# A change to a kernel

A Trainium2 kernel in raw Bass for eight cores. Each change is traced through the code before it is run; then its result is given, and at the end why.

## The inputs

From the reference program:

~~~python
kernel_name = 'mk_sandwich_d1_jaxref_1024_4cd6b0'
def setup_inputs(seed: int = 0):
    np.random.seed(seed)
    _w = jnp.asarray
    def _L0_attn_setup():
        import jax, jax.numpy as jnp
        import numpy as np
        B, N, QD = (4, 4096, 1024)
        HEADS, DIM_HEAD = (8, 64)
        HID = HEADS * DIM_HEAD
        SCALE = DIM_HEAD ** (-0.5)
        key = jax.random.key(seed)
        ks = jax.random.split(key, 6)
        s_in = 1.0 / np.sqrt(QD)
        s_h = 1.0 / np.sqrt(HID)
        return {'x': jax.random.normal(ks[0], (B, N, QD), dtype=jnp.float32), 'Wq': jax.random.uniform(ks[1], (QD, HID), jnp.float32, -s_in, s_in), 'Wk': jax.random.uniform(ks[2], (QD, HID), jnp.float32, -s_in, s_in), 'Wv': jax.random.uniform(ks[3], (QD, HID), jnp.float32, -s_in, s_in), 'Wo': jax.random.uniform(ks[4], (HID, QD), jnp.float32, -s_h, s_h), 'bo': jax.random.uniform(ks[5], (QD,), jnp.float32, -s_h, s_h)}
    _L0_attn_in = _L0_attn_setup()
    def _L0_ffn_setup():
        import jax, jax.numpy as jnp
        import numpy as np
        TOP_K = 2
        key = jax.random.key(seed)
        ks = jax.random.split(key, 8)
        B, S, D = (2, 2048, 1024)
        N_r, N_s = (16, 2)
        u = jax.random.normal(ks[0], (B, S, D), dtype=jnp.float32)
        centroids = jax.random.normal(ks[1], (N_r, D), dtype=jnp.float32)
        expert_biases = jnp.zeros((N_r,), dtype=jnp.float32)
        Wr = jax.random.normal(ks[2], (N_r, D, D), dtype=jnp.float32) * (1.0 / np.sqrt(D))
        br = jax.random.normal(ks[3], (N_r, D), dtype=jnp.float32) * 0.01
        Ws = jax.random.normal(ks[4], (N_s, D, D), dtype=jnp.float32) * (1.0 / np.sqrt(D))
        bs = jax.random.normal(ks[5], (N_s, D), dtype=jnp.float32) * 0.01
        return {'u': u, 'centroids': centroids, 'expert_biases': expert_biases, 'Wr': Wr, 'br': br, 'Ws': Ws, 'bs': bs}
    _L0_ffn_in = _L0_ffn_setup()
    _d = {
        "L0_attn_x": _L0_attn_in["x"],
        "L0_attn_Wq": _L0_attn_in["Wq"],
        "L0_attn_Wk": _L0_attn_in["Wk"],
        "L0_attn_Wv": _L0_attn_in["Wv"],
        "L0_attn_Wo": _L0_attn_in["Wo"],
        "L0_attn_bo": _L0_attn_in["bo"],
        "L0_ffn_centroids": _L0_ffn_in["centroids"],
        "L0_ffn_expert_biases": _L0_ffn_in["expert_biases"],
        "L0_ffn_Wr": _L0_ffn_in["Wr"],
        "L0_ffn_br": _L0_ffn_in["br"],
        "L0_ffn_Ws": _L0_ffn_in["Ws"],
        "L0_ffn_bs": _L0_ffn_in["bs"],
    }
    _x0 = _d["L0_attn_x"]
    _d["L0_attn_x"] = jax.random.normal(jax.random.fold_in(jax.random.key(seed), 1), (8, 4096, 1024), dtype=_x0.dtype)
    del _x0
    return _d
~~~

## The kernel

This version passes the check below. Parts that the changes do not touch are left out, as marked.

~~~python
from contextlib import contextmanager
import numpy as np
import ml_dtypes
import concourse.bass as bass
import concourse.mybir as mybir
from concourse.bass_utils import run_bass_kernel_spmd
F32 = mybir.dt.float32
BF16 = mybir.dt.bfloat16
U32 = mybir.dt.uint32
I32 = mybir.dt.int32
AF = mybir.ActivationFunctionType
ALU = mybir.AluOpType
AX = mybir.AxisListType
N_CORES = 8
NTOK = 4096
D = 1024
P = 128
NT = NTOK // P
NG = NT // 4
# ... lines 20 to 23 left out
NE = 16
NSH = 2
EPS = 1e-5
CAP = NTOK // P
NSLOT = 2 * NTOK // P + NE - 1
# ... lines 29 to 34 stand in the diff
class Queues:
    def __init__(self):
        self.lists = {k: [] for k in "PVAGS"}
        self.count = {}
        self.token = {}
# ... lines 40 to 42 left out
    def own(self, eng, fn):
        self.lists[eng].append((fn, None, 0))
    def put(self, eng, key, fn, chan=None, n=1):
        chan, step = (chan, 16 * n) if chan else (eng, 1)
        self.count[chan] = self.count.get(chan, 0) + step
        assert key not in self.token, key
        self.token[key] = (chan, self.count[chan])
        self.lists[eng].append((fn, chan, step))
    def wait(self, e, *key):
        chan, value = self.token[key]
        mark = (self.now, chan)
        if self.seen.get(mark, 0) < value:
            self.seen[mark] = value
            e.wait_ge(self.sem[chan], value)
    def emit(self, eng, e):
        self.now = eng
        for fn, chan, step in self.lists[eng]:
            done = fn(e)
            if chan is None:
                continue
            if chan != eng:
                for one in done:
                    one.then_inc(self.sem[chan], 16)
            else:
                if done is not None:
                    done.then_inc(self.sem[chan], 1)
@contextmanager
def from_table(nc, e, prefix, tab, row, cols):
    first = nc.next_id()
    regs = [e.alloc_register(f"row{row}_{c}_{first}") for c, _ in cols]
    for reg, (c, _) in zip(regs, cols):
# ... lines 74 to 82 left out
        e.free_register(bass.RegisterHandle(name=tmp.name, engine=tmp.engine))
def build_nc():
# ... lines 85 to 105 left out
    xd = internal("xd", [NE * NTOK, D], BF16)
    yr = internal("yr", [NSLOT * P, D], F32)
    gtd = internal("gtd", [NE + NSH, NTOK], BF16)
    size = 212736
    base, _ = nc.bump_sbuf(size, "left", align_bytes=128)
# ... lines 111 to 114 left out
    WB = 131072
# ... lines 116 to 126 left out
    upper = sq[:, P:2 * P]
    ones = sq[:, 2 * P:3 * P]
    rows3 = sq[:, 3 * P:4 * P]
    ct = const("ct", [P, 8 * NE], BF16)
    ebr = const("ebr", [P, NE], F32)
    cst = const("cst", [P, 80], F32)
    iota16 = cst[:, 0:16]
    ebase = cst[:, 16:32]
# ... lines 135 to 140 left out
    pos = const("pos", [P, 2 * NT], U32)
    gate = const("gate", [P, 2 * NT], F32)
# ... lines 143 to 146 left out
    eall = const("eall", [P, 2 * NT], F32)
# ... lines 148 to 165 left out
    s4 = const("s4", [P, 64], F32)
    mx = const("mx", [P, 32], F32)
    mi = const("mi", [P, 32], U32)
    d4 = const("d4", [P, 68], F32)
    e4 = const("e4", [P, 68], F32)
    mf = const("mf", [P, 8], F32)
    oh = [const(f"oh{i}", [P, 64], F32) for i in range(2)]
    Mc = const("Mc", [P, 80], BF16)
    M4 = const("M4", [P, 64], BF16)
    rt1 = const("rt1", [P, 64], F32)
    rt2 = const("rt2", [P, 64], F32)
    Gb = const("Gb", [P, 64], BF16)
    assert cur[0] - RO >= 2 * D
    sm4 = const("sm4", [P, 4], F32)
    posf = const("posf", [P, 8], F32)
    TM = (cur[0] + 127) // 128 * 128
# ... lines 182 to 208 left out
    ub = [at(f"ub{i}", [P, D], BF16, (WB + 16384 if i < 8 else TM + 4096 - 16384) + i * 2048) for i in range(NU)]
    uT = [at(f"uT{i}", [P, D], BF16, TM + i * 2048) for i in range(2)]
    gts = at("gts", [NE, 512], BF16, TM + 16384)
# ... lines 212 to 218 left out
    rr = [at(f"rr{i}", [P, D], F32, WB + (i * 4096 if i < 4 else 32768)) for i in range(5)]
    zo = [at(f"zo{i}", [P, D], F32, WB + 36864 + i * 4096) for i in range(2)]
    uT2 = [at(f"uT2_{i}", [P, D], BF16, WB + 45056 + i * 2048) for i in range(2)]
    gtx = [at(f"gtx{i}", [NE + NSH, NTOK // 4], BF16, V8 + i * 2048) for i in range(2)]
    acc = [at(f"acc{i}", [P, D], F32, TM + i * 4096) for i in range(3)]
    ub2 = [at(f"ub2_{i}", [P, D], BF16, (TM + 12288 if i < 2 else V8) + i * 2048) for i in range(4)]
    brx = at("brx", [NE + NSH, D], BF16, RO)
    assert TM + 17408 <= size, (TM, size)
    PA = nc.alloc_psum_tensor
    pa = [PA(f"pa{i}", [P, 1024], F32) for i in range(2)]
    pm = [pa[0][:, 0:512], pa[0][:, 512:1024], pa[1][:, 0:512], pa[1][:, 512:1024]]
    pT = [PA(f"pT{i}", [P, 1024], BF16) for i in range(2)]
    pkf = PA("pkf", [P, 1024], F32)
    pK = [pkf[:, i * 512:(i + 1) * 512].bitcast(BF16) for i in range(2)]
    psr = pkf[:, 0:512]
    prk = pkf[:, 512:1024]
    last_row = []
    Q = Queues()
    put, wait = Q.put, Q.wait
    class Ring:
        def __init__(self, n):
            self.n, self.users, self.rel = n, {}, []
        def take(self, key, release):
            k = len(self.rel)
            prev = self.rel[k - self.n] if k >= self.n else None
            self.rel.append(release)
            self.users[key] = (k % self.n, prev)
        def bank(self, key):
            return self.users[key][0]
        def free(self, e, key):
            prev = self.users[key][1]
            if prev is not None:
                wait(e, *prev)
    rT = Ring(2)
    rM = Ring(4)
    def setup():
        put("S", ("sq",), lambda e: [e.dma_start(out=sq[:], in_=sq_in[:])], "d_sq")
        for t in range(8):
            X(t)
        def v0(e):
            e.memset(epsc[:], EPS)
            e.memset(ones16[:], 1.0)
            e.memset(Mc[:], 0.0)
            return e.memset(ctx[:], 0.0)
        put("V", ("set",), v0)
        put("G", ("wk",), lambda e: (wait(e, "X", 0), [e.dma_start(out=wkb[:], in_=wk[:])])[-1], "d_wk")
        put("G", ("wv",), lambda e: (wait(e, "X", 3), [e.dma_start(out=wvb[:], in_=wv[:])])[-1], "d_wv")
        put("G", ("wq",), lambda e: (wait(e, "wk"), [e.dma_start(out=wqb[:], in_=wq[:])])[-1], "d_wq")
    def tables_in(g):
        if g == 1:
            put("S", ("bof",), lambda e: [e.dma_start(out=bof[:], in_=bo[:])], "d_bof")
            put("S", ("cst",), lambda e: [e.dma_start(out=cst[:], in_=cst_in[:])], "d_cst")
            put("S", ("ebr",), lambda e: [e.dma_start(out=ebr[:], in_=ebi[:])], "d_ebr")
            put("G", ("ct",), lambda e: [e.dma_start(out=ct[:], in_=cen[:])], "d_ct")
# ... lines 273 to 277 left out
    def X(t):
        def f(e):
            if t >= RES + 4:
                wait(e, "H", t - 4)
            if t >= 8:
                wait(e, "X", t - 8)
            if t == 4:
                wait(e, "wk")
            return [e.dma_start(out=xt(t)[:], in_=xin[t * P:(t + 1) * P, :])]
        put("S", ("X", t), f, f"d_x{t % 8}")
    def ST(t):
        g, i = divmod(t, 4)
        def f(e):
            wait(e, "X", t)
            if g >= 2:
                wait(e, "RS", g - 2)
            b = bn[t % 2]
            e.bn_stats(b[:, 0:6], xt(t)[:, 0:512])
            e.bn_stats(b[:, 6:12], xt(t)[:, 512:1024])
            e.drain()
            return e.bn_aggr(ag[g % 2][:, 2 * i:2 * i + 2], b[:, 0:12])
# ... lines 299 to 313 left out
        def f(e):
            wait(e, "RS", g)
            if t >= 2:
                wait(e, "TH", t - 2)
            return e.tensor_scalar(hb[t % 2][:], xt(t)[:], ag[g % 2][:, 2 * i:2 * i + 1],
                                   rs[g % 2][:, i:i + 1], ALU.subtract, ALU.mult)
        put("V", ("H", t), f)
    def TH(t):
        key = ("TH", t)
# ... lines 323 to 335 left out
        def f(e):
            wait(e, "TH", t)
            if g >= 2:
                wait(e, "Q", 4 * (g - 2) + 3)
            o = hT[g % 2][:].rearrange("p (k n) -> p k n", k=8)[:, :, i * P:(i + 1) * P]
            return e.copy(o, pT[rT.bank(("TH", t))][:].rearrange("p (k n) -> p k n", k=8))
        put("A", ("EH", t), f)
    def K(g, c):
        key = ("K", g, c)
# ... lines 345 to 369 left out
        def f(e):
            wait(e, "KM", g, c)
            if g >= 1:
                wait(e, "TK", g - 1, c)
            if g >= 2:
                wait(e, "EU", g - 2)
            return e.activation(ekT[c][:], pm[rM.bank(("K", g, c))], AF.Exp, bias=nmk[g % 2][:, c:c + 1],
                                accum_out=sgk[g % 2][:, c:c + 1])
        put("A", ("KE", g, c), f)
    def TK(g, c):
        def f(e):
            wait(e, "KE", g, c)
            if g >= 1:
                wait(e, "EK", g - 1, 1)
            for i in range(4):
                m = e.transpose(pK[i // 2][:, (i % 2) * 512 + c * P:(i % 2) * 512 + (c + 1) * P],
                                ekT[c][:, i * P:(i + 1) * P], eye)
            return m
        put("P", ("TK", g, c), f)
    def EK(g, h):
        def f(e):
            wait(e, "TK", g, 3)
            if g >= 1:
                wait(e, "E", g - 1)
            return e.copy(ek[h][:], pK[h])
# ... lines 395 to 397 left out
        key = ("V", t)
# ... lines 399 to 410 left out
        def f(e):
            wait(e, "V", t)
            if t >= 4:
                wait(e, "E", t // 4 - 1)
            return e.copy(vb[t % 4][:], pm[rM.bank(("V", t))])
        put("A", ("EV", t), f)
    def E(g):
        key = ("E", g)
# ... lines 419 to 433 left out
        def f(e):
            wait(e, "DK", g)
            wait(e, "EU", g - 1)
            return e.activation(alk[:], dmk[:], AF.Exp)
# ... lines 438 to 463 left out
        key = ("Q", t)
        rM.take(key, ("QS", t))
        def f(e):
            if g == 0:
                wait(e, "wq")
            rM.free(e, key)
            for k in range(8):
                m = e.matmul(pm[rM.bank(key)], hT[g % 2][:, k * 512 + i * P:k * 512 + (i + 1) * P],
                             wqb[:, k * HID:(k + 1) * HID], start=(k == 0), stop=(k == 7))
            return m
# ... lines 474 to 479 left out
        def f(e):
            wait(e, "Q", t)
            if t >= 2:
                wait(e, "QE", t - 2)
            b = pm[rM.bank(("Q", t))]
            e.tensor_reduce(nqm[t % 2][:].rearrange("p (h o) -> p h o", o=1), heads(b), AX.X, ALU.max, negate=True)
            e.drain()
            return e.tensor_tensor(heads(qs[t % 2][:]), heads(b), over(nqm[t % 2][:]), ALU.add)
        put("V", ("QS", t), f)
    def QE(t):
        def f(e):
            wait(e, "QS", t)
            if t >= 2:
                wait(e, "QN", t - 2)
            return e.activation(qe[t % 2][:], qs[t % 2][:], AF.Exp)
        put("A", ("QE", t), f)
    def QR(t):
        def f(e):
            wait(e, "QE", t)
            if t >= 2:
                wait(e, "QN", t - 2)
            e.tensor_reduce(qsm[t % 2][:].rearrange("p (h o) -> p h o", o=1), heads(qe[t % 2][:]), AX.X, ALU.add)
            e.drain()
            return e.reciprocal(rq[t % 2][:], qsm[t % 2][:])
        put("V", ("QR", t), f)
    def QN(t):
        def f(e):
            wait(e, "QR", t)
            if t >= 2:
                wait(e, "TQ", t - 2)
            return e.tensor_tensor(heads(qn[t % 2][:]), heads(qe[t % 2][:]), over(rq[t % 2][:]), ALU.mult)
        put("G", ("QN", t), f)
    def TQ(t):
        key = ("TQ", t)
        rT.take(key, ("EQ", t))
        def f(e):
            wait(e, "QN", t)
            rT.free(e, key)
            for c in range(4):
                m = e.transpose(pT[rT.bank(key)][:, c * P:(c + 1) * P], qn[t % 2][:, c * P:(c + 1) * P], eye)
            return m
        put("P", key, f)
    def EQ(t):
        def f(e):
            wait(e, "TQ", t)
            return e.copy(qT[t][:], pT[rT.bank(("TQ", t))][:, 0:512])
# ... lines 526 to 549 left out
        def f(e):
            if q >= 4:
                wait(e, "PS", q - 4)
            return [e.dma_start(out=stg[q % 4][:], in_=wr[n][:, c])]
# ... lines 554 to 556 left out
        def f(e):
            wait(e, "PL", q)
            return [e.dma_start(out=wbf[n][:, c], in_=stg[q % 4][:])]
# ... lines 560 to 707 left out
    def WO():
        def wo_f(e):
            wait(e, "K", NG - 1, 3)
            return [e.dma_start(out=wob[:], in_=wo[:])]
        put("G", ("wo",), wo_f, "d_wo")
    def TC():
        key = ("TC",)
        rT.take(key, ("EC",))
        def tc(e):
            wait(e, "EU", NG - 1)
# ... lines 718 to 722 left out
        put("V", ("EC",), lambda e: (wait(e, "TC"), e.tensor_copy(ctxT[:], pT[rT.bank(key)][:, 0:512]))[-1])
# ... lines 724 to 765 left out
    def X2(t):
        def f(e):
            wait(e, "Q", NT - 1)
            if t >= RES + 12:
                wait(e, "WSO", NG - 1)
            if t >= RES + 14:
                for q in range(4 * len(PRE) - 4, 4 * len(PRE)):
                    wait(e, "PS", q)
            return [e.dma_start(out=xh[t][:], in_=xin[t * P:(t + 1) * P, :])]
# ... lines 775 to 792 left out
    def S1(t):
        def f(e):
# ... lines 795 to 798 left out
            e.bn_stats(b[:, 0:6], pa[t % 2][:, 0:512])
            e.bn_stats(b[:, 6:12], pa[t % 2][:, 512:1024])
            e.drain()
            return e.bn_aggr(ag[t % 2][:, 0:2], b[:, 0:12])
        put("V", ("S1", t), f)
    def R1(t):
        def f(e):
            wait(e, "S1", t)
            if t >= 2:
                wait(e, "Y", t - 2)
            e.activation(lv[t % 2][:, 0:1], ag[t % 2][:, 1:2], AF.Ln, bias=epsc[:])
            e.drain()
            return e.activation(rs[t % 2][:, 0:1], lv[t % 2][:, 0:1], AF.Exp, scale=-0.5)
        put("A", ("R1", t), f)
    def Y(t):
        def f(e):
# ... lines 815 to 817 left out
            e.tensor_tensor(cA[:, t:t + 1], ag[t % 2][:, 0:1], rs[t % 2][:, 0:1], ALU.mult)
            e.scalar_tensor_tensor(xh[t][:], pa[t % 2][:], rs[t % 2][:, 0:1], xh[t][:], ALU.mult, ALU.add,
                                   accum_out=sml[t % 2][:, 0:1])
            e.drain()
            return e.tensor_scalar(nm2[:, t:t + 1], sml[t % 2][:, 0:1], -1.0 / D, None, ALU.mult)
        put("V", ("Y", t), f)
    def un(t):
        return ub[(t - NT + NU) % NU]
    def SQ(t):
# ... lines 827 to 833 stand in the diff
            e.activation(sml[t % 2][:, 2:3], sml[t % 2][:, 1:2], AF.Ln, bias=epsc[:], scale=1.0 / D)
            e.drain()
            m = e.activation(rs2[:, t:t + 1], sml[t % 2][:, 2:3], AF.Exp, scale=-0.5)
            if t % 2:
# ... lines 838 to 841 left out
    def U(t):
        def f(e):
            wait(e, "SQ", t)
            if t % 2:
                return e.tensor_scalar(un(t)[:], xh[t][:], nm2[:, t:t + 1], rs2[:, t:t + 1], ALU.add, ALU.mult)
            e.drain()
            return e.activation(un(t)[:], xh[t][:], AF.Identity, bias=nr2[:, t:t + 1], scale=rs2[:, t:t + 1])
        put("V" if t % 2 else "A", ("U", t), f)
    def TU(t):
        key = ("TU", t)
        rT.take(key, ("EU2", t))
        def f(e):
            wait(e, "U", t)
            rT.free(e, key)
            for k in range(8):
                m = e.transpose(pT[rT.bank(key)][:, k * P:(k + 1) * P], un(t)[:, k * P:(k + 1) * P], eye)
            return m
        put("P", key, f)
    def EU2(t):
        def f(e):
            wait(e, "TU", t)
            if t >= 2:
# ... lines 864 to 906 stand in the diff
        def f(e):
# ... lines 908 to 964 stand in the diff
        rT.take(key, ("EG", b))
# ... lines 966 to 1016 stand in the diff
                W(s + 1)
            if 0 <= s - 3 < NT:
# ... lines 1019 to 1035 stand in the diff
                R1(s)
                Y(s)
            if 0 <= s - 1 < NT:
# ... lines 1039 to 1048 stand in the diff
            if 24 + q < 4 * len(PRE):
                if odd:
                    PS(24 + q)
                else:
                    PL(24 + q)
# ... lines 1054 to 1056 left out
    def ZZ():
        def zz(e):
            wait(e, "W", 17)
            return e.memset(zero[:], 0.0)
# ... lines 1061 to 1068 stand in the diff
        S = s4[:, 32:48]
        A = s4[:, 48:64]
        B = d4[:, 0:16]
        off = d4[:, 16:32]
        tmp = d4[:, 32:48]
        sc = [mx[:, i:i + 1] for i in range(24)]
        big = xsT[0][:].bitcast(F32)
        tf = at("tf", [P, 8], F32, TM + 15488)
# ... lines 1077 to 1083 stand in the diff
            e.tensor_tensor(big.rearrange("p (a c) -> p a c", a=16),
                            n16.rearrange("p (a o) -> p a o", o=1).to_broadcast([P, 16, 32]),
                            thr32.rearrange("p (o c) -> p o c", o=1).to_broadcast([P, 16, 32]), ALU.is_gt)
            e.tensor_scalar(A, n16, pcol, None, ALU.add)
            dr()
            e.tensor_reduce(T.rearrange("p (a o) -> p a o", o=1), big.rearrange("p (a c) -> p a c", a=16), AX.X, ALU.add)
            e.tensor_tensor(tmp, A, ebase, ALU.add)
            dr()
            e.scalar_tensor_tensor(B, T, float(P), A, ALU.mult, ALU.is_le)
            dr()
            e.scalar_tensor_tensor(tmp, B, float(2 * NE * NTOK), tmp, ALU.mult, ALU.add)
# ... lines 1095 to 1097 left out
        def tb(e):
            wait(e, "ZX")
            dr = e.drain
            e.tensor_tensor_scan(S, ones16[:], T, 0.0, ALU.mult, ALU.add)
            dr()
            e.tensor_scalar(sc[21], S[:, 15:16], -1.0, pcol, ALU.add, ALU.min)
            e.tensor_scalar(sc[22], S[:, 15:16], -1.0, pcol, ALU.add, ALU.is_ge)
            dr()
            e.tensor_tensor(S, S, T, ALU.subtract)
            e.tensor_scalar(sc[18], sc[22], -3.0, 3.0, ALU.mult, ALU.add)
            e.tensor_scalar(sc[23], sc[21], -1.0, None, ALU.add)
# ... lines 1109 to 1111 left out
            e.tensor_scalar(tmp, iota16, -float(NTOK), None, ALU.mult)
            dr()
            e.reduce_sum(sc[0], A, axis=AX.X)
            e.reduce_sum(sc[1], B, axis=AX.X)
            e.scalar_tensor_tensor(off, S, float(P), tmp, ALU.mult, ALU.add)
            dr()
            e.tensor_tensor(tmp, A, S, ALU.mult)
            dr()
            e.reduce_max(sc[2], tmp, axis=AX.X)
            e.tensor_scalar(sc[3], sc[0], -1.0, None, ALU.add)
            e.tensor_tensor(sc[5], sc[0], sc[1], ALU.subtract)
            dr()
            e.tensor_tensor(sc[4], sc[21], sc[2], ALU.subtract)
            e.tensor_tensor(sc[6], sc[5], sc[22], ALU.mult)
            e.tensor_scalar(sc[7], sc[0], 15.0, None, ALU.is_le)
            e.tensor_scalar(sc[16], sc[0], 1.0, 16.0, ALU.add, ALU.min)
            dr()
            e.tensor_scalar(tf[:, 5:6], sc[3], float(CAP), sc[4], ALU.mult, ALU.add)
            e.tensor_tensor(sc[14], sc[6], sc[7], ALU.mult)
            e.tensor_tensor(tf[:, 1:2], sc[6], sc[0], ALU.mult)
# ... lines 1132 to 1134 left out
            e.reduce_sum(sc[10], A[:, 0:5], axis=AX.X)
            e.reduce_sum(sc[11], B[:, 0:5], axis=AX.X)
            e.tensor_tensor(sc[19], sc[14], sc[16], ALU.mult)
            dr()
            e.tensor_scalar(sc[12], sc[10], -3.0, sc[3], ALU.mult, ALU.add)
            e.tensor_scalar(tf[:, 3:4], sc[11], -3.0, sc[16], ALU.mult, ALU.add)
            e.tensor_scalar(sc[20], sc[19], PRE[-1] + 0.5, None, ALU.is_le)
            dr()
            e.scalar_tensor_tensor(sc[20], sc[19], NE - 0.5, sc[20], ALU.is_ge, ALU.add)
            dr()
            e.tensor_scalar(tf[:, 0:1], sc[12], sc[18], 3.0, ALU.add, ALU.min)
            e.tensor_tensor(tf[:, 4:5], sc[20], sc[19], ALU.mult)
            dr()
            e.tensor_tensor(tf[:, 2:3], sc[19], tf[:, 4:5], ALU.subtract)
# ... lines 1149 to 1161 stand in the diff
                out=xd[:], out_offset=bass.IndirectOffsetOnAxis(ap=zidx[:, n:n + 1], axis=0),
                in_=zero[:], in_offset=None, bounds_check=last_row[0], oob_is_err=False)]
        put("G", ("ZF", n), f, f"d_zf{n % 8}")
    def YP(n):
# ... lines 1166 to 1173 stand in the diff
                e.tensor_scalar(rt1[:], eall[:], float(c), off[:, c:c + 1], ALU.is_equal, ALU.mult)
                e.drain()
                m = e.tensor_tensor(yf[:], yf[:], rt1[:], ALU.add)
                e.drain()
            return m if n < 3 else e.tensor_copy(ypos[:], yf[:])
        put("V", ("YP", n), f)
    def LD0(n):
        def f(e):
# ... lines 1182 to 1188 stand in the diff
                for k in range(NE - 8, NE):
                    wait(e, "ZF", k)
            if n:
                for q in range(4 * n - 4, 4 * n):
# ... lines 1193 to 1195 left out
        put("G", ("LD0", n), f, f"d_v{n}" if n else "d_w0", 4)
    def loads_until(n):
        kind = [m for m in range(NE + 1) if (m in PRE or m == NE) == (n in PRE or n == NE)]
        return sum(m <= n and m % 3 == n % 3 for m in kind)
    def fetch(e, b, src, chan, part):
        for h in part:
            e.dma_start(out=wfull[:, b * WSZ + h * QTR:b * WSZ + (h + 1) * QTR],
                        in_=src[:, h * QTR:(h + 1) * QTR]).then_inc(Q.sem[f"{chan}{b}"], 16)
    def by_buffer(e, buf, one):
        with e.If_eq(buf, 0):
            one(0)
        with e.Else():
            with e.If_eq(buf, 1):
                one(1)
            with e.Else():
                one(2)
    def WL(j, h):
        def f(e):
            wait(e, "TB")
            wait(e, "MM2", j - 1)
            with from_table(nc, e, "Pool", tabi, j, ((2, NE - 1), (3, 2))) as ((reg, val), (buf, _)):
                with e.If_ne(reg, 0):
                    src = wr[bass.ds(val, 1), :, :].rearrange("a p c -> (a p) c")
                    by_buffer(e, buf, lambda b: fetch(e, b, src, "d_w", (2 * h, 2 * h + 1)))
        Q.own("G", f)
    def WH(j):
        def f(e):
            if j == 1:
                wait(e, "TB")
                for q in range(4 * len(PRE) - 4, 4 * len(PRE)):
                    wait(e, "PS", q)
                wait(e, "WSO", NG - 1)
            wait(e, "MM2", j - 1)
            with from_table(nc, e, "Pool", tabi, j, ((4, NE), (3, 2))) as ((reg, val), (buf, _)):
                with e.If_ne(reg, 0):
                    src = wbf[bass.ds(val, 1), :, :].rearrange("a p c -> (a p) c")
                    by_buffer(e, buf, lambda b: fetch(e, b, src, "d_v", range(4)))
        Q.own("G", f)
    xb = xd.rearrange("(b p) d -> b p d", p=P)
    def XL(j):
        def f(e):
# ... lines 1237 to 1244 stand in the diff
                wait(e, "TX2", j - 4)
            with from_table(nc, e, "SP", tabi, j, ((5, NE * CAP - 1),)) as ((_, block),):
                return [e.dma_start(out=xs[j % 4][:], in_=xb[bass.ds(block, 1), :, :].rearrange("a p d -> (a p) d"))]
        put("S", ("XL", j), f, f"d_xl{j % 4}")
    def TX2(j):
        key = ("TX2", j)
        rT.take(key, ("EX", j))
        def f(e):
            wait(e, "XL", j)
            rT.free(e, key)
            for k in range(8):
                m = e.transpose(pT[rT.bank(key)][:, k * P:(k + 1) * P], xs[j % 4][:, k * P:(k + 1) * P], eye)
            return m
        put("P", key, f)
    def EX(j):
        def f(e):
            wait(e, "TX2", j)
            if j < 2:
                wait(e, "TB")
            if j >= 2:
                wait(e, "MM2", j - 2)
            b = pT[rT.bank(("TX2", j))]
            if j % 2:
                return e.tensor_copy(xsT[1][:], b[:])
            return e.copy(xsT[0][:], b[:])
        put("V" if j % 2 else "A", ("EX", j), f)
    def MM2(j):
        def f(e, o):
            wait(e, "EX", j)
            if j == 0:
                wait(e, "TB")
                wait(e, "Y", NT - 1)
            if j >= 2:
                wait(e, "EO", j - 2, o)
            return None
        def both(e, b, first):
            with e.If_ne(first, 0):
                for n in range(b, min(NE, j + 1), 3):
                    with e.If_eq(first, n + 1):
                        e.wait_ge(Q.sem[f"d_v{b}" if n in PRE else f"d_w{b}"], 64 * loads_until(n))
            for o in range(2):
                for k in range(8):
                    c = b * WSZ + k * D + o * 512
                    m = e.matmul(pa[j % 2][:, o * 512:(o + 1) * 512], xsT[j % 2][:, k * P:(k + 1) * P],
                                 wfull[:, c:c + 512], start=(k == 0), stop=(k == 7))
                m.then_inc(Q.sem["P"], 1)
        def none(e):
            for o in range(2):
                e.matmul(pa[j % 2][:, o * 512:o * 512 + P], eye, eye, start=True, stop=True).then_inc(Q.sem["P"], 1)
        def f0(e):
            f(e, 0)
            f(e, 1)
            with from_table(nc, e, "PE", tabi, j, ((0, 3), (1, NE))) as ((buf, _), (first, _)):
# ... lines 1298 to 1307 left out
        Q.count["P"] = Q.count.get("P", 0) + 1
        Q.token[("MM1", j)] = ("P", Q.count["P"])
        put("P", ("MM2", j), f0)
    def EO(j, o):
        def f(e):
# ... lines 1313 to 1320 stand in the diff
            if o == 0:
                return e.copy(ro[j % 3][:, s], pa[j % 2][:, s])
            return e.tensor_copy(ro[j % 3][:, s], pa[j % 2][:, s])
        put("A" if o == 0 else "V", ("EO", j, o), f)
    def YS(j):
        def f(e):
            wait(e, "EO", j, 0)
            wait(e, "EO", j, 1)
            return [e.dma_start(out=yr[j * P:(j + 1) * P, :], in_=ro[j % 3][:])]
        put("S", ("YS", j), f, f"d_ys{j % 3}")
    def experts():
# ... lines 1332 to 1334 left out
        for n in range(4, NE):
# ... lines 1336 to 1341 left out
        for j in range(NSLOT):
            if j + 4 < NSLOT:
                XL(j + 4)
            if j + 1 < NSLOT:
                TX2(j + 1)
                EX(j + 1)
            MM2(j)
# ... lines 1349 to 1357 stand in the diff
                WH(j + 1)
            if j >= 1:
                WL(j, 1)
    def BR():
        def brx_f(e):
            wait(e, "YP", 3)
            return [e.dma_start(out=brx[0:NE, :], in_=brr[:])]
        put("G", ("BRX",), brx_f, "d_brx")
        put("G", ("BSX",), lambda e: [e.dma_start(out=brx[NE:NE + NSH, :], in_=bss[:])], "d_bsx")
    def slots_done(e):
        wait(e, "MM2", NSLOT - 1)
# ... lines 1369 to 1375 stand in the diff
                wait(e, "SH", 8 * (c - 1) - 1)
            return [e.dma_start(out=gtx[c % 2][:], in_=gtd[:, c * (NTOK // 4):(c + 1) * (NTOK // 4)])]
        put("S", ("GTX", c), f, f"d_gtx{c % 2}")
    def UR(t):
        def f(e):
# ... lines 1381 to 1391 left out
            return e.tensor_scalar(ub2[t % 4][:], xh[t][:], nm2[:, t:t + 1], rs2[:, t:t + 1], ALU.add, ALU.mult)
        put("V" if t % 2 else "A", ("UR", t), f)
    def TS(t):
        key = ("TS", t)
        rT.take(key, ("ES", t))
        def f(e):
            wait(e, "UR", t)
            rT.free(e, key)
            for k in range(8):
                m = e.transpose(pT[rT.bank(key)][:, k * P:(k + 1) * P], ub2[t % 4][:, k * P:(k + 1) * P], eye)
            return m
        put("P", key, f)
    def ES(t):
        def f(e):
            wait(e, "TS", t)
            if t == 0:
                slots_done(e)
            if t >= 2:
                wait(e, "SH", t - 2)
            return e.activation(uT2[t % 2][:], pT[rT.bank(("TS", t))][:], AF.Copy, scale=0.5)
        put("A", ("ES", t), f)
    def SH(t):
        def f(e):
            wait(e, "ES", t)
            if t == 0:
                e.wait_ge(Q.sem["d_v1"], 64 * loads_until(NE))
# ... lines 1418 to 1425 left out
            for o in range(2):
                b = pa[t % 2][:, o * 512:(o + 1) * 512]
# ... lines 1428 to 1436 left out
    def RG(t, k):
        n = 2 * t + k
        def f(e):
            if n == 0:
                slots_done(e)
                for j in range(NSLOT - 3, NSLOT):
# ... lines 1443 to 1464 stand in the diff
            wait(e, "RG", t, 1)
# ... lines 1466 to 1472 stand in the diff
        put("V", ("C2", t), g)
    def RF(t):
        def f(e):
            wait(e, "C2", t)
# ... lines 1477 to 1479 left out
            e.activation(pkf[:], acc[t % 3][:], AF.Square, bias=s[:, 1:2], accum_out=s[:, 2:3])
# ... lines 1481 to 1483 left out
            return e.activation(s[:, 4:5], s[:, 3:4], AF.Exp, scale=-0.5)
        put("A", ("RF", t), f)
    def BF(t):
        def g(e):
# ... lines 1488 to 1491 left out
            return e.tensor_scalar(fb[t % 2][:, 0:1], s[:, 1:2], s[:, 4:5], cA[:, t:t + 1], ALU.mult, ALU.subtract)
        put("V", ("BF", t), g)
    def Z(t):
        def f(e):
            wait(e, "BF", t)
            if t >= 2:
                wait(e, "OUT", t - 2)
            return e.activation(zo[t % 2][:], xh[t][:], AF.Identity, bias=fb[t % 2][:, 0:1])
        put("A", ("Z", t), f)
    def O(t):
        def g(e):
            wait(e, "Z", t)
            return e.scalar_tensor_tensor(zo[t % 2][:], acc[t % 3][:], sml[t % 2][:, 4:5], zo[t % 2][:],
                                          ALU.mult, ALU.add)
# ... lines 1506 to 1554 left out
        def f(e):
            wait(e, "set")
            return e.memset(hv[:], 0.5)
# ... lines 1558 to 1573 left out
    with nc.Block() as block:
        @block.sync
        def _(e):
            Q.emit("S", e)
        @block.gpsimd
        def _(e):
# ... lines 1580 to 1584 left out
        def _(e):
            Q.emit("P", e)
        @block.vector
        def _(e):
            Q.emit("V", e)
        @block.scalar
        def _(e):
# ... lines 1592 to 1638 left out
~~~

## The check

Each version is built for the chip and then run in the instruction-level simulator with its race detector on. The run must end, and the outputs must be finite and agree with the reference within bounds. A version can fail by a data race, a semaphore race, a deadlock, NaN or inf, wrong values, a read of memory that it has not written, or a refusal by the build. The simulator fills memory that was never written with NaN and refuses most reads of bytes that still belong to an earlier tile.

## Change 1, to the kernel above

~~~diff
--- before.py
+++ after.py
@@ -29,6 +29,8 @@
 NU = 13
 RES = 13
 PRE = range(1, 9)
+BATCHES = [(4 * b, 4) for b in range(7)] + [(28, 2), (30, 2)]
+NB = len(BATCHES)
 QTR = 2 * D
 WSZ = 8 * D
 HALF = WSZ // 2
@@ -827,7 +829,7 @@
         def f(e):
             wait(e, "Y", t)
             if t >= NU:
-                wait(e, "SCAT", (t - NU) // 4)
+                wait(e, "SCAT", batch_of[t - NU])
                 wait(e, "TU", t - NU)
             e.activation(un(t)[:], xh[t][:], AF.Square, bias=nm2[:, t:t + 1], accum_out=sml[t % 2][:, 1:2])
             e.drain()
@@ -864,43 +866,52 @@
                 wait(e, "SC", t - 2)
             return e.copy(uT[t % 2][:], pT[rT.bank(("TU", t))][:])
         put("A", ("EU2", t), f)
+    batch_of = [b for b, (_, w) in enumerate(BATCHES) for _ in range(w)]
+    def col(t, k):
+        t0, w = BATCHES[batch_of[t]]
+        return 2 * t0 + k * w + t - t0
+    def scores(b):
+        return psr[:, b % 2 * 64:b % 2 * 64 + 16 * BATCHES[b][1]]
     def SC(t):
-        b, i = divmod(t, 4)
+        b = batch_of[t]
+        i = t - BATCHES[b][0]
         def f(e):
             wait(e, "EU2", t)
             if t == 0:
                 wait(e, "ct")
-            if b >= 1 and i == 0:
-                wait(e, "RA", b - 1)
+            if b >= 2 and i == 0:
+                wait(e, "RA", b - 2)
             for k in range(8):
-                m = e.matmul(psr[:, i * 16:(i + 1) * 16], uT[t % 2][:, k * P:(k + 1) * P],
+                m = e.matmul(scores(b)[:, i * 16:(i + 1) * 16], uT[t % 2][:, k * P:(k + 1) * P],
                              ct[:, k * NE:(k + 1) * NE], start=(k == 0), stop=(k == 7))
             return m
         put("P", ("SC", t), f)
-    def g4(ap):
-        return ap.rearrange("p (i c) -> p i c", i=4)
-    def bc(ap):
-        return ap.rearrange("p (i o) -> p i o", o=1).to_broadcast([P, 4, 16])
-    def bt(ap):
-        return ap.rearrange("p (o c) -> p o c", o=1).to_broadcast([P, 4, 16])
+    def gw(ap, w):
+        return ap.rearrange("p (i c) -> p i c", i=w)
+    def bc(ap, w):
+        return ap.rearrange("p (i o) -> p i o", o=1).to_broadcast([P, w, 16])
+    def bt(ap, w):
+        return ap.rearrange("p (o c) -> p o c", o=1).to_broadcast([P, w, 16])
     def RA(b):
-        def f(e):
-            wait(e, "SC", 4 * b + 3)
+        t0, w = BATCHES[b]
+        def f(e):
+            wait(e, "SC", t0 + w - 1)
             if b == 0:
                 wait(e, "ebr")
                 wait(e, "cst")
             if b >= 1:
                 wait(e, "RX", b - 1)
-            e.tensor_tensor(g4(s4[:]), g4(psr[:, 0:64]), bt(ebr[:]), ALU.add)
-            e.drain()
-            for i in range(4):
+            s = s4[:, 0:16 * w]
+            e.tensor_tensor(gw(s, w), gw(scores(b), w), bt(ebr[:], w), ALU.add)
+            e.drain()
+            for i in range(w):
                 e.max(mx[:, 8 * i:8 * i + 8], s4[:, 16 * i:16 * i + 16])
             e.drain()
-            for i in range(4):
+            for i in range(w):
                 e.max_index(mi[:, 8 * i:8 * i + 8], mx[:, 8 * i:8 * i + 8], s4[:, 16 * i:16 * i + 16])
-            m3 = g4(mx[:])
-            dd = g4(d4[:])
-            e.tensor_tensor(dd[:, :, 0:16], g4(s4[:]), m3[:, :, 0:1].to_broadcast([P, 4, 16]), ALU.subtract)
+            m3 = gw(mx[:, 0:8 * w], w)
+            dd = gw(d4[:, 0:17 * w], w)
+            e.tensor_tensor(dd[:, :, 0:16], gw(s, w), m3[:, :, 0:1].to_broadcast([P, w, 16]), ALU.subtract)
             return e.tensor_tensor(dd[:, :, 16:17], m3[:, :, 1:2], m3[:, :, 0:1], ALU.subtract)
         put("V", ("RA", b), f)
     def RX(b):
@@ -908,57 +919,65 @@
             wait(e, "RA", b)
             if b >= 1:
                 wait(e, "RW", b - 1)
-            return e.activation(e4[:], d4[:], AF.Exp)
+            n = 17 * BATCHES[b][1]
+            return e.activation(e4[:, 0:n], d4[:, 0:n], AF.Exp)
         put("A", ("RX", b), f)
     def RB(b):
+        w = BATCHES[b][1]
+        before = BATCHES[b - 1][1] if b else 4
         def f(e):
             wait(e, "RA", b)
             if b >= 1:
                 wait(e, "RK", b - 1)
                 wait(e, "RC", b - 1)
-            e.tensor_copy(g4(mf[:]), g4(mi[:])[:, :, 0:2])
-            e.drain()
-            mff = g4(mf[:])
+            mff = gw(mf[:, 0:2 * w], w)
+            e.tensor_copy(mff, gw(mi[:, 0:8 * w], w)[:, :, 0:2])
+            e.drain()
             for k in range(2):
-                e.tensor_tensor(g4(oh[k][:]), bt(iota16), mff[:, :, k:k + 1].to_broadcast([P, 4, 16]), ALU.is_equal)
-            e.drain()
-            e.tensor_tensor(M4[:], oh[0][:], oh[1][:], ALU.add)
-            e.tensor_copy(Mc[:, 0:16], Mc[:, 64:80])
-            e.drain()
-            for i in range(4):
+                e.tensor_tensor(gw(oh[k][:, 0:16 * w], w), bt(iota16, w), mff[:, :, k:k + 1].to_broadcast([P, w, 16]),
+                                ALU.is_equal)
+            e.drain()
+            e.tensor_tensor(M4[:, 0:16 * w], oh[0][:, 0:16 * w], oh[1][:, 0:16 * w], ALU.add)
+            e.tensor_copy(Mc[:, 0:16], Mc[:, 16 * before:16 * (before + 1)])
+            e.drain()
+            for i in range(w):
                 m = e.tensor_tensor(Mc[:, 16 * (i + 1):16 * (i + 2)], Mc[:, 16 * i:16 * (i + 1)],
                                     M4[:, 16 * i:16 * (i + 1)], ALU.add)
-                if i < 3:
+                if i < w - 1:
                     e.drain()
             return m
         put("V", ("RB", b), f)
     def RW(b):
+        t0, w = BATCHES[b]
         def f(e):
             wait(e, "RX", b)
             wait(e, "RB", b)
             if b >= 1:
                 wait(e, "TG", b - 1)
-            e.tensor_reduce(sm4[:].rearrange("p (i o) -> p i o", o=1), g4(e4[:])[:, :, 0:16], AX.X, ALU.add)
-            e.drain()
-            gg = gate[:, 8 * b:8 * b + 8].rearrange("p (k i) -> p k i", k=2)
-            e.reciprocal(gate[:, 8 * b:8 * b + 4], sm4[:])
-            e.drain()
-            e.tensor_tensor(gate[:, 8 * b + 4:8 * b + 8].rearrange("p (i o) -> p i o", o=1),
-                            gate[:, 8 * b:8 * b + 4].rearrange("p (i o) -> p i o", o=1),
-                            g4(e4[:])[:, :, 16:17], ALU.mult)
-            e.drain()
-            e.tensor_tensor(g4(rt1[:]), g4(oh[0][:]), bc(gate[:, 8 * b:8 * b + 4]), ALU.mult)
-            e.tensor_tensor(g4(rt2[:]), g4(oh[1][:]), bc(gate[:, 8 * b + 4:8 * b + 8]), ALU.mult)
-            e.drain()
-            return e.tensor_tensor(Gb[:], rt1[:], rt2[:], ALU.add)
+            ex = gw(e4[:, 0:17 * w], w)
+            g0 = gate[:, 2 * t0:2 * t0 + w]
+            g1 = gate[:, 2 * t0 + w:2 * t0 + 2 * w]
+            e.tensor_reduce(sm4[:, 0:w].rearrange("p (i o) -> p i o", o=1), ex[:, :, 0:16], AX.X, ALU.add)
+            e.drain()
+            e.reciprocal(g0, sm4[:, 0:w])
+            e.drain()
+            e.tensor_tensor(g1.rearrange("p (i o) -> p i o", o=1), g0.rearrange("p (i o) -> p i o", o=1),
+                            ex[:, :, 16:17], ALU.mult)
+            e.drain()
+            n = 16 * w
+            e.tensor_tensor(gw(rt1[:, 0:n], w), gw(oh[0][:, 0:n], w), bc(g0, w), ALU.mult)
+            e.tensor_tensor(gw(rt2[:, 0:n], w), gw(oh[1][:, 0:n], w), bc(g1, w), ALU.mult)
+            e.drain()
+            return e.tensor_tensor(Gb[:, 0:n], rt1[:, 0:n], rt2[:, 0:n], ALU.add)
         put("V", ("RW", b), f)
     def RK(b):
+        n = 16 * BATCHES[b][1]
         def f(e):
             wait(e, "RB", b)
             if b >= 1:
                 wait(e, "RC", b - 1)
-            e.matmul(prk[:, 0:64], upper, M4[:], start=True, stop=False)
-            return e.matmul(prk[:, 0:64], ones, Mc[:, 0:64], start=False, stop=True)
+            e.matmul(prk[:, 0:n], upper, M4[:, 0:n], start=True, stop=False)
+            return e.matmul(prk[:, 0:n], ones, Mc[:, 0:n], start=False, stop=True)
         put("P", ("RK", b), f)
     def TG(b):
         key = ("TG", b)
@@ -966,51 +985,76 @@
         def f(e):
             wait(e, "RW", b)
             rT.free(e, key)
-            for i in range(4):
+            for i in range(BATCHES[b][1]):
                 m = e.transpose(pT[rT.bank(key)][0:NE, i * P:(i + 1) * P], Gb[:, i * 16:(i + 1) * 16], eye)
             return m
         put("P", key, f)
     def EG(b):
+        t0, w = BATCHES[b]
         def f(e):
             wait(e, "TG", b)
             if b >= 1:
                 wait(e, "GD", b - 1)
-            return e.copy(gts[:], pT[rT.bank(("TG", b))][0:NE, 0:512])
+            return e.copy(gts[:, 0:w * P], pT[rT.bank(("TG", b))][0:NE, 0:w * P])
         put("A", ("EG", b), f)
         def g(e):
             wait(e, "EG", b)
-            return [e.dma_start(out=gtd[0:NE, b * 512:(b + 1) * 512], in_=gts[:])]
+            return [e.dma_start(out=gtd[0:NE, t0 * P:(t0 + w) * P], in_=gts[:, 0:w * P])]
         put("S", ("GD", b), g, "d_gd")
     def RC(b):
+        t0, w = BATCHES[b]
         def f(e):
             wait(e, "RK", b)
-            e.tensor_tensor(g4(s4[:]), g4(prk[:, 0:64]), bt(ebase), ALU.add)
-            e.drain()
-            e.tensor_tensor(rt1[:], s4[:], oh[0][:], ALU.mult)
-            e.tensor_tensor(rt2[:], s4[:], oh[1][:], ALU.mult)
-            e.drain()
-            e.tensor_reduce(posf[:, 0:4].rearrange("p (i o) -> p i o", o=1), g4(rt1[:]), AX.X, ALU.add)
-            e.tensor_reduce(posf[:, 4:8].rearrange("p (i o) -> p i o", o=1), g4(rt2[:]), AX.X, ALU.add)
-            e.tensor_copy(eall[:, 8 * b:8 * b + 8].rearrange("p (k i) -> p k i", k=2), mf[:].rearrange("p (i k) -> p k i", k=2))
-            e.drain()
-            return e.tensor_copy(pos[:, 8 * b:8 * b + 8], posf[:])
+            n = 16 * w
+            e.tensor_tensor(gw(s4[:, 0:n], w), gw(prk[:, 0:n], w), bt(ebase, w), ALU.add)
+            e.drain()
+            e.tensor_tensor(rt1[:, 0:n], s4[:, 0:n], oh[0][:, 0:n], ALU.mult)
+            e.tensor_tensor(rt2[:, 0:n], s4[:, 0:n], oh[1][:, 0:n], ALU.mult)
+            e.drain()
+            e.tensor_reduce(posf[:, 0:w].rearrange("p (i o) -> p i o", o=1), gw(rt1[:, 0:n], w), AX.X, ALU.add)
+            e.tensor_reduce(posf[:, w:2 * w].rearrange("p (i o) -> p i o", o=1), gw(rt2[:, 0:n], w), AX.X, ALU.add)
+            e.tensor_copy(eall[:, 2 * t0:2 * (t0 + w)].rearrange("p (k i) -> p k i", k=2),
+                          mf[:, 0:2 * w].rearrange("p (i k) -> p k i", k=2))
+            e.drain()
+            return e.tensor_copy(pos[:, 2 * t0:2 * (t0 + w)], posf[:, 0:2 * w])
         put("V", ("RC", b), f)
-    def SCAT(b):
-        def f(e):
-            wait(e, "RC", b)
-            wait(e, "U", 4 * b + 2)
-            wait(e, "U", 4 * b + 3)
-            if b >= 2:
-                wait(e, "SCAT", b - 2)
+    def SCAT(b, part=None):
+        t0, w = BATCHES[b]
+        def f(e):
+            if not part:
+                wait(e, "RC", b)
+                wait(e, "U", t0 + w - 2)
+                wait(e, "U", t0 + w - 1)
+                if b >= 2:
+                    wait(e, "SCAT", b - 2)
+            else:
+                wait(e, "S1", min(NT - 1, t0 + w + 5 + part))
             return [e.indirect_dma_start(
-                out=xd[:], out_offset=bass.IndirectOffsetOnAxis(ap=pos[:, 8 * b + 4 * k + i:8 * b + 4 * k + i + 1], axis=0),
-                in_=un(4 * b + i)[:], in_offset=None,
-                bounds_check=last_row[0], oob_is_err=False) for i in range(4) for k in range(2)]
-        put("G", ("SCAT", b), f, f"d_sc{b % 2}", 8)
+                out=xd[:], out_offset=bass.IndirectOffsetOnAxis(ap=pos[:, col(t, k):col(t, k) + 1], axis=0),
+                in_=un(t)[:], in_offset=None,
+                bounds_check=last_row[0], oob_is_err=False)
+                for t in (range(t0, t0 + w) if part is None else (t0 + part,)) for k in range(2)]
+        if part is None or part == w - 1:
+            key = ("SCAT", b)
+        else:
+            key = ("SCAT", b, part)
+        put("G", key, f, f"d_sc{b % 2}", 2 * w if part is None else 2)
     def second_pass():
-        for s in range(NT + 7):
-            b, i = divmod(s - 7, 4)
-            router = 0 <= b < NG
+        plan = {}
+        for b, (t0, w) in enumerate(BATCHES):
+            done = t0 + w + 3
+            late = b >= NB - 3
+            steps = (0, 1, 1, 2) if b == NB - 3 else (0, 0, 0, 1) if late else (0, 1, 2, 3)
+            for one, i in zip((RA, RB, RC, RW), steps):
+                if one is not RW or b < NB - 1:
+                    plan.setdefault(done + i, []).append((one, b))
+            if late:
+                plan[done + steps[2]].append((SCAT, b))
+            else:
+                for i in range(w):
+                    plan.setdefault(done + 2 + i, []).append((SCAT, b, i))
+        for s in range(NT + 4):
+            todo = sorted(plan.get(s, []), key=lambda p: p[0] is not RW)
             if 0 <= s - 2 < NT:
                 TU(s - 2)
             if s + 1 < NT:
@@ -1019,17 +1063,12 @@
                 SC(s - 3)
             if s < NT:
                 S1(s)
-            if router and i == 0:
-                RA(b)
-            if router and i == 1:
-                RB(b)
-                RK(b)
-            if router and i == 2:
-                RC(b)
-                SCAT(b)
-            if router and i == 3 and b < NG - 1:
-                RW(b)
-                TG(b)
+            for one, *which in todo:
+                one(*which)
+                if one is RB:
+                    RK(*which)
+                if one is RW:
+                    TG(*which)
             if 0 <= s - 1 < NT:
                 SQ(s - 1)
             if s < NT:
@@ -1039,10 +1078,11 @@
                 U(s - 1)
             if 0 <= s - 2 < NT:
                 EU2(s - 2)
-            if router and i == 0:
-                RX(b)
-            if router and i == 3 and b < NG - 1:
-                EG(b)
+            for one, *which in todo:
+                if one is RA:
+                    RX(*which)
+                if one is RW:
+                    EG(*which)
             if 0 <= s - 3 and RES + s - 3 < NT:
                 X2(RES + s - 3)
             q, odd = divmod(s, 2)
@@ -1061,8 +1101,9 @@
         put("V", ("ZZ",), zz)
     def tables():
         def cn(e):
-            wait(e, "RB", NG - 1)
-            return e.matmul(psr[:, 128:144], ones, Mc[:, 64:80], start=True, stop=True)
+            wait(e, "RB", NB - 1)
+            w = BATCHES[-1][1]
+            return e.matmul(psr[:, 128:144], ones, Mc[:, 16 * w:16 * (w + 1)], start=True, stop=True)
         put("P", ("CN",), cn)
         n16 = s4[:, 0:16]
         T = s4[:, 16:32]
@@ -1077,7 +1118,7 @@
         def zx(e):
             wait(e, "CN")
             wait(e, "SC", NT - 1)
-            wait(e, "RX", NG - 1)
+            wait(e, "RX", NB - 1)
             dr = e.drain
             e.tensor_copy(n16, psr[:, 128:144])
             dr()
@@ -1149,13 +1190,12 @@
             dr()
             return e.tensor_copy(tabi[:], tf[:, 0:6])
         put("V", ("TB",), tb)
-        RW(NG - 1)
-        TG(NG - 1)
-        EG(NG - 1)
     def ZF(n):
         def f(e):
             wait(e, "ZX")
             wait(e, "ZZ")
+            if n == 1:
+                wait(e, "TB")
             if n >= 8:
                 wait(e, "ZF", n - 8)
             return [e.indirect_dma_start(
@@ -1166,8 +1206,8 @@
         off = d4[:, 16:32]
         def f(e):
             if n == 0:
-                wait(e, "GD", NG - 1)
-                wait(e, "TG", NG - 1)
+                wait(e, "GD", NB - 1)
+                wait(e, "TG", NB - 1)
                 e.tensor_copy(yf[:], pos[:])
                 e.drain()
             for c in range(4 * n, 4 * n + 4):
@@ -1182,7 +1222,7 @@
             if n == 0:
                 wait(e, "W", 15)
             if n == 1:
-                wait(e, "SCAT", NG - 2)
+                wait(e, "SCAT", batch_of[NT - 6])
                 wait(e, "TU", NT - 6)
             if n == 2:
                 wait(e, "W", NT - 1)
@@ -1237,8 +1277,8 @@
             if j == 0:
                 wait(e, "TB")
                 wait(e, "W", NT - 1)
-                wait(e, "SCAT", NG - 2)
-                wait(e, "SCAT", NG - 1)
+                wait(e, "SCAT", NB - 2)
+                wait(e, "SCAT", NB - 1)
             if j < NE:
                 wait(e, "ZF", j)
             if j >= 4:
@@ -1313,8 +1353,8 @@
             wait(e, "MM1" if o == 0 else "MM2", j)
             if j < 3:
                 wait(e, "TB")
-                wait(e, "SCAT", NG - 2)
-                wait(e, "SCAT", NG - 1)
+                wait(e, "SCAT", NB - 2)
+                wait(e, "SCAT", NB - 1)
             else:
                 wait(e, "YS", j - 3)
             s = slice(o * 512, (o + 1) * 512)
@@ -1349,9 +1389,13 @@
             EO(j, 0)
             EO(j, 1)
             YS(j)
-            if 4 <= j < 8:
-                YP(j - 4)
-            if j == 8:
+            if j == 1:
+                RW(NB - 1)
+                TG(NB - 1)
+                EG(NB - 1)
+            if 5 <= j < 9:
+                YP(j - 5)
+            if j == 9:
                 BR()
             if j + 1 < NSLOT:
                 WL(j + 1, 0)
@@ -1369,7 +1413,7 @@
     def GT(c):
         def f(e):
             if c == 0:
-                wait(e, "GD", NG - 1)
+                wait(e, "GD", NB - 1)
                 wait(e, "HD")
                 slots_done(e)
             if c >= 2:
@@ -1443,22 +1487,20 @@
                     wait(e, "YS", j)
             if n >= 5:
                 wait(e, "C2" if (n - 5) % 2 else "C1", (n - 5) // 2)
-            b, i = divmod(t, 4)
-            c = 8 * b + 4 * k + i
+            c = col(t, k)
             return [e.indirect_dma_start(
                 out=rr[n % 5][:], out_offset=None, in_=yr[:],
                 in_offset=bass.IndirectOffsetOnAxis(ap=ypos[:, c:c + 1], axis=0),
                 bounds_check=last_row[1], oob_is_err=False)]
         put("G", ("RG", t, k), f, f"d_rg{n % 5}")
     def CC(t):
-        b, i = divmod(t, 4)
         a = acc[t % 3]
         def f(e):
             wait(e, "SH", t)
             wait(e, "RG", t, 0)
             if t >= 3:
                 wait(e, "O", t - 3)
-            return e.scalar_tensor_tensor(a[:], rr[2 * t % 5][:], gate[:, 8 * b + i:8 * b + i + 1], pa[t % 2][:],
+            return e.scalar_tensor_tensor(a[:], rr[2 * t % 5][:], gate[:, col(t, 0):col(t, 0) + 1], pa[t % 2][:],
                                           ALU.mult, ALU.add)
         put("V", ("C1", t), f)
         def g(e):
@@ -1466,7 +1508,7 @@
             wait(e, "C1", t)
             if t >= 2:
                 wait(e, "RF", t - 2)
-            e.scalar_tensor_tensor(a[:], rr[(2 * t + 1) % 5][:], gate[:, 8 * b + 4 + i:8 * b + 5 + i],
+            e.scalar_tensor_tensor(a[:], rr[(2 * t + 1) % 5][:], gate[:, col(t, 1):col(t, 1) + 1],
                                    a[:], ALU.mult, ALU.add, accum_out=sml[t % 2][:, 0:1])
             e.drain()
             return e.tensor_scalar(sml[t % 2][:, 1:2], sml[t % 2][:, 0:1], -1.0 / D, None, ALU.mult)
~~~

### Trace

1. The hunks in order.
- Constants: `BATCHES` is seven batches of 4 tiles, then (28, 2) and (30, 2); `NB` = 9.
- `SQ`: its wait is indexed by `batch_of`.
- `SC`/`RA`: scores alternate between `psr[:, 0:64]` and `psr[:, 64:128]`, and the wait becomes `RA(b - 2)`. `g4` becomes `gw`, with width w.
- `RX`, `RB`, `RW`, `RK`, `TG`, `EG`, `GD`, `RC`: widths become w; `gate`, `pos` and `eall` are indexed from 2*t0.
- `SCAT`: optional `part` on channels `d_sc0/1`, with `S1` as its only wait in the split form.
- `second_pass`: a `plan` dictionary sets the steps.
- `tables`, `YP`, `XL`, `EO`, `GT`: tokens renamed to `NB`; `LD0` waits `SCAT` of `batch_of[NT - 6]`; `ZF(1)` also waits `TB`.
- `experts`: the last `RW/TG/EG` moves after slot 1, and `YP` to slots 5 to 8.
- `RG`/`CC`: columns come from `col`.

2. Batch columns. `col(t, k)` is `2 * t0 + k * w + t - t0`. For t=0 it gives 0 and 4. For t=13 (t0=12, w=4) it gives 25 and 29. For t=31 (t0=30, w=2) it gives 61 and 63. `RC(8)` writes `pos[:, 60:64]` from `posf[:, 0:4]`, k-major, and `RW(8)` writes `gate` 60:62 and 62:64. The layouts agree, and the last column is 63 of 64.

3. The running count in `Mc`. Does the carry survive a width change? `RB(b)` copies `Mc[:, 16 * before:16 * (before + 1)]`. For b=0, before=4, so 64:80, zeroed in `v0`. For b=7, before=4 and 64:80 is batch 6's end. For b=8, before=2 and 32:48 is batch 7's end. `CN` reads 32:48 after `RB(8)`. At w=2 the loop writes 16:32 and 32:48, and the source copy precedes these after a drain. This closes.

4. Steps for batch 0. `done = t0 + w + 3` = 7. The plan puts `RA` at 7, `RB` and `RK` at 8, `RC` at 9 and `RW` at 10. The `SCAT` parts go at `done + 2 + i`: 9, 10, 11, 12. For batches 0 to 5 every part takes the `else` arm: `wait(e, "S1", min(NT - 1, t0 + w + 5 + part))`. Part 0 waits `S1(9)`, part 1 `S1(10)`, part 3 `S1(12)`.

5. Does `S1(9)` cover the write of `pos`? Part 0 reads `pos[:, 0:1]` and `pos[:, 4:5]` as offsets. Their writer is the last line of `RC(0)`, on V. At s=9 the builder runs `S1(s)` first and then `for one, *which in todo: one(*which)`, so `RC(0)` enters V's list after `S1(9)`. `put` hands out V's count in that order, so the token of `S1(9)` is smaller than that of `RC(0)`. The wait is met when `RC(0)` has not necessarily begun, and `RC(0)` still waits for `RK(0)` on P.

6. Could something earlier on G carry the order? G's printed kinds in this phase are the `SCAT` parts, and the cast copies around `PL`/`PS` may be there too; their printed waits name only `PL` and `PS`. `X2` names `Q`, `WSO` and `PS`. None names `RC`. For batch 1, part 0 waits `S1(13)`, while `RC(1)` is also planned at 13 after it, and the preceding scatter's wait was `S1(12)`. The same gap opens in each of the batches 0 to 5. The queues of some of those kinds are in left-out lines, but their wait lists are printed.

7. Part 1 waits `S1(10)`, put after `RC(0)` on V. The Trainium skill's PSUM page calls the VectorE queue strict FIFO and says an engine-attached increment fires on completion, so V's count at `S1(10)` includes `RC(0)`. Parts 1 to 3 are ordered; only part 0 is bare. The finding is an unordered write and read of `pos`.

8. Are the rows in `un(t)` ready? `RA(0)`, at step 7 on V, waits `SC(3)`, which follows `EU2(3)`, `TU(3)`, `U(3)`, with `TU(2)`, which waits `U(2)`, earlier on P. `S1(9)` comes after `RA(0)` on V. The rows are covered.

9. Can the semaphore `d_sc0` be met by the wrong increments now that `SCAT(b - 2)` is no longer awaited? For b=2, part 0 is at step 17 and waits `S1(17)`. `SQ(13)` waits `SCAT(0)`, and `U(13)`, on V at step 14, waits `SQ(13)`. V's count at `S1(17)` includes `U(13)`, so all 128 counts of batch 0 have landed. For b=5, part 0 waits `S1(29)` and `U(25)` waited `SQ(25)`, which waited `SCAT(3)`. Batches 6 to 8 keep the explicit wait. Within a batch only the last part's total is waited for. This closes.

10. The PSUM scores. Both halves of `scores(b)` lie in `psr = pkf[:, 0:512]`, 512 fp32 columns or 2 KiB: one bank. `SC(4)` has b=1, and `if b >= 2 and i == 0` skips any `RA` wait. It waits `EU2(4)` only. `RA(0)` waits `SC(3)` and reads `psr[:, 0:64]` on V. Does anything hold `SC(4)` until `RA(0)` has read? P's list has `SC(4)` at step 7 and `RK(0)` at step 8, so no `RA`-dependent item precedes it. `EU2(4)` waits `TU(4)` and `SC(2)`. Its chain back through `U(4)`, `SQ(4)` and `Y(4)` sits at V steps 4 and 5, before `RA(0)`.

11. So `SC(4)` may write the bank while `RA(0)` reads it. The Trainium skill's PSUM page says a TensorE write and a VectorE read on one bank and quadrant raise a collision even at disjoint columns. For b=2, `SC(8)` waits `RA(0)`, while `RA(1)` reads the other half: the same gap. The byte ranges are disjoint and the data stays, since `start=True` clears bits and not data, and each 8-matmul group ends before the next starts. The fault is a bank conflict, not wrong sums.

12. The late steps. For batch 6, done=31: `RA` 31, `RB` and `RC` 32, `RW` 33. For batch 7, done=33: `RA`, `RB`, `RC` 33 and `RW` 34. Batch 8 is all at 35, the last trip of `range(NT + 4)`. `RB(7)` waits `RC(6)`, earlier on V. The sort puts `RW` first, so at step 33 `RW(6)` precedes `RB(7)` rewriting `oh`. At step 35 `RW(7)`, from 34, is already past. `RW(8)` moves to slot 1 and `YP(0)` at slot 5 waits `GD(8)`, issued by then. `S4`/`rt1` are shared in V order. No cycle appears in the printed waits.

13. The moved `RW(8)` reads `e4` and `oh`, which no printed table line rewrites, and `TB` uses `d4` and `s4` only after `RX(8)` through `ZX`. `YP` uses `rt1` later on V. This closes.

14. Weighing. Two unordered pairs stand. The first is `SC(4)` writing the bank that `RA(0)` reads; its overlap depends on timing. The second is `SCAT(b, 0)` reading `pos` before `RC(b)`, in six batches. That one has no ordering on any schedule: the scatter is released by `S1(9)`, directly ahead of `RC(0)` in V's list. It might also show as a read of unwritten `pos`, but a race detector names the pair as a data race, and the bank conflict is of the same kind. The forecast is a data race, met early in the second pass.

Verdict before the run: it fails with a data race (chance of passing: 6 in 100).

### Result

The version failed with a data race.

~~~text
PsumBankConflict: PSUM bank conflict (core 0): DVE READ(pkf) and the earlier PE WRITE(pkf) both use PSUM bank 6, partitions 0-31, and nothing orders them: the earlier instruction is PE instruction #1598 and engine DVE is only synchronized with PE instructions through #1572.
Prior Instruction I-17465 :  PE Matmult out=[dt.float32@pkf_set+64:[[1024, 128], [1, 16]]] in=[dt.bfloat16@ct_76_set+112:[[128, 128], [1, 16]], dt.bfloat16@uT0_217_set+896:[[1024, 128], [1, 128]]] start_tensor_calc=False stop_tensor_calc=True tile_size=(128, 128) tile_position=(0, 0)  update:S[s_P]++1
Current Instruction I-32793 : DVE TensorTensor out=[dt.float32@s4_116_set:[[64, 128], [1, 64]]] in=[dt.float32@pkf_set:[[1024, 128], [1, 64]], dt.float32@ebr_77_set:[[16, 128], [0, 4], [1, 16]]] op=AluOpType.add 
~~~

## Trying a fix

Steps 10 and 11 found it: column +64, `uT0` and `ct`+112 fit `SC(4)`'s last matmul, PE #1598; `RA(0)`'s `TensorTensor` knows PE only through #1572. Both halves share bank 6, so `SC` needs `RA(b - 1)`. Steps 5 to 7's `pos` gap needs `RC(b)`.

~~~diff
--- before.py
+++ after.py
@@ -880,6 +880,6 @@
             if t == 0:
                 wait(e, "ct")
-            if b >= 2 and i == 0:
-                wait(e, "RA", b - 2)
+            if b >= 1 and i == 0:
+                wait(e, "RA", b - 1)
             for k in range(8):
                 m = e.matmul(scores(b)[:, i * 16:(i + 1) * 16], uT[t % 2][:, k * P:(k + 1) * P],
@@ -1029,4 +1029,5 @@
                     wait(e, "SCAT", b - 2)
             else:
+                wait(e, "RC", b)
                 wait(e, "S1", min(NT - 1, t0 + w + 5 + part))
             return [e.indirect_dma_start(
~~~

Each batch's first score matmul now follows the previous batch's bank read, and every split scatter follows its `pos` write. `RA(b - 1)` needs scores already earlier on P, also at the narrow batches, and from b = 2 the earlier `RX(b - 2)`, and `RC(b)` needs no later Pool work, so no cycle appears. Counts are unchanged. The remaining risk is a fault the first one hid: the `d_sc` channels without an explicit wait, or left-out aliases touched by the moved `RW(8)`. Chance of passing: 80 in 100.

The patched version passed the check.

The run confirms that the first hunk cures the bank conflict; the patched version was not run on a chip. It gives up the overlap of `RA(b - 1)` with the next batch's first `SC`, so the alternating halves no longer buy that overlap. "Steps 5 to 7's `pos` gap needs `RC(b)`" is false: `if not part:` is true at part 0, which already waits `RC(b)` and, from batch 2, `SCAT(b - 2)`. The second hunk emits no wait.

## Why change 1 failed

The deciding rule, from the Trainium skill's PSUM page and the message, is that engines are kept apart by bank and quadrant, not by bytes. Before the change `wait(e, "RA", b - 1)` at `i == 0` kept TensorE off the bank until VectorE had read it. On a chip an overlap raises `PSUM_COLLISION`, and the page says colliding reads mostly return wrong data (not run).

The trace in hindsight. Steps 10 and 11 found the reported fault, but step 14 ranked a false one above it. The root is `if not part:`, which is true for part 0. Step 4, "every part takes the `else` arm": only parts 1 to 3 do. Step 5, "`S1(9)`" as part 0's wait: it waits `RC(0)`, `U(2)` and `U(3)`. Step 1, "`S1` as its only wait", step 6, "None names `RC`", and step 7, "only part 0 is bare", fall with it. Step 9, "`SCAT(b - 2)` is no longer awaited": part 0 waits for it. Step 14, "no ordering on any schedule": there is one, in the failing version as in the patched version. Step 10, `U(4)` "sits at V steps": even tiles go to A, and the printed instructions of `SQ(4)` are activations, which also belong to A. Step 11, "The fault is a bank conflict, not wrong sums", holds for the byte ranges only: on a chip a colliding read mostly returns wrong data, so the scores that `RA` reads could be wrong. Step 6's `S1(13)`, step 9's `S1(17)` and `S1(29)`, and step 14's "released by `S1(9)`" fail in the same way: none of them is a wait of part 0.

To carry over. When a PSUM region is double-buffered to drop a wait between TensorE writes and VectorE reads, check that the two halves lie in different 2 KiB banks or in different 32-partition quadrants, not merely in different columns; and evaluate a branch such as `if not part:` at 0 before calling a wait missing.
